# A change to a kernel

A Trainium2 kernel in raw Bass. Each change is traced through the code before it is run; then its result is given, and at the end why.

## The inputs

From the reference program:

~~~python
kernel_name = 'mk_adaln_d1_jaxref_r4_bd0e4c'
~~~

The reference program's inputs, by name, type and shape:

~~~text
L0_attn_hidden_states: float32 [4, 1024, 256]
L0_attn_Wq: float32 [256, 256]
L0_attn_Wk: float32 [256, 256]
L0_attn_Wv: float32 [256, 256]
L0_attn_Wg: float32 [256, 256]
L0_attn_Wo: float32 [256, 256]
L0_attn_lepe_w: float32 [256, 1, 5]
L0_attn_lepe_b: float32 [256]
L0_ffn_router_weight: float32 [32, 256]
L0_ffn_e_score_bias: float32 [32]
L0_ffn_gate_up_proj: float32 [32, 256, 256]
L0_ffn_down_proj: float32 [32, 256, 128]
L0_ffn_shared_gate_w: float32 [256, 256]
L0_ffn_shared_up_w: float32 [256, 256]
L0_ffn_shared_down_w: float32 [256, 256]
L0_c: float32 [4, 256]
L0_wmod: float32 [256, 1536]
~~~

## The kernel

This version passes the check below. Parts that the changes do not touch are left out, as marked.

~~~python
from contextlib import ExitStack
import numpy as np
import concourse.bass as bass
from concourse import mybir
F32 = mybir.dt.float32
I32 = mybir.dt.int32
U32 = mybir.dt.uint32
ALU = mybir.AluOpType
ACT = mybir.ActivationFunctionType
AX_X = mybir.AxisListType.X
PE, DVE, ACTE, SP = mybir.EngineType.PE, mybir.EngineType.DVE, mybir.EngineType.Activation, mybir.EngineType.SP
P = 128
B, S, D = 4, 1024, 256
H, DK = 8, 32
HW = DK // 2
C = D // P
# ... lines 17 to 19 left out
HALF = 512
HALVES = S // HALF
TPH = HALF // P
PAIRS = TILES // 2
T = B * S
# ... lines 25 to 27 left out
E, I, TOPK = 32, 128, 6
WCOLS = C * 2 * I + D
DOWN = C * 2 * I
# ... lines 31 to 36 left out
ROW = D + 2 * E
REGION = T + P
BLOCKS = T * TOPK // P + E
OUT_ROWS = TOPK * T
BUF = 8
# ... lines 42 to 45 left out
BY_DVE = [[k for k in range(TOPK) if k not in by_pe] for by_pe in BY_PE]
# ... lines 47 to 52 stand in the diff
BEFORE = 5
LAST, AMONG = [BEFORE], [BEFORE + 1, BEFORE + 2]
TAIL = [0, 1, 2, LAST[0], 3, 4] + AMONG
UNIT = PART // 2
UNITS = [(i, n) for i in AMONG for n in range(PART // UNIT)]
assert sorted(TAIL) == list(range(PARTS))
CLEAR = FIN - 1
FULL = (T - S) * TOPK // P - E
assert FULL == BLOCKS // 2 and FULL % UNROLL == 0
FIRST_UNIT = FULL // UNROLL - len(UNITS)
UNIT_LOADS = FIRST_UNIT * LAPS
def adaln_block_kernel(nc, x, w_q, w_k, w_v, w_g, w_o, lepe_w, lepe_b, w_router, e_bias, w_experts,
                       w_sg, w_su, w_sd, c_t, w_mod, rope_dim, consts, rank_consts, out):
    ctx = ExitStack()
    with ctx:
        def sb(name, shape, dt=F32):
            return ctx.enter_context(nc.sbuf_tensor(name, shape, dt))
        def psum(name, shape):
            return ctx.enter_context(nc.psum_tensor(name, shape, F32))
        def sem(name):
            return ctx.enter_context(nc.semaphore(name))
        rows = nc.dram_tensor("expert_rows", ((E + 1) * REGION, ROW), F32, kind="Internal").ap()
        h2_cols = nc.dram_tensor("h2_cols", (PARTS - 2, P, C, HALF), F32, kind="Internal").ap()
        outs = nc.dram_tensor("expert_outs", (OUT_ROWS, D), F32, kind="Internal").ap()
        ps_narrow = psum("ps_narrow", [P, 2, 512])
        ps_wide = psum("ps_wide", [P, 2, 2, 512])
        ps_kv = psum("ps_kv", [P, C, 512])
# ... lines 80 to 82 left out
        ident = cst[:, 0:P]
# ... lines 84 to 88 left out
        before = rcst[:, 0:P]
        ones = rcst[:, P:2 * P]
        base1 = rcst[:, 2 * P:2 * P + E]
        tok0 = rcst[:, 2 * P + E:2 * P + E + TILES]
        block_no = rcst[0:E, 2 * P + E + TILES:2 * P + E + TILES + FULL]
        ended = rcst[0:E, 2 * P + E + TILES + FULL:2 * P + E + TILES + 2 * FULL]
        pad_no = rcst[:, 2 * P + E + TILES + BLOCKS:2 * P + E + TILES + BLOCKS + 1]
        pad_row = sb("pad_row", [P, ROW])
        seen = sb("seen", [P, TILES + 1, E])
        ecol = sb("ecol", [E, 8])
        ecol_i = sb("ecol_i", [E, 4], I32)
        table = sb("table", [1, 2, BLOCKS], I32)
        pad_f = sb("pad_f", [1, E])
# ... lines 102 to 108 stand in the diff
            n = int(np.prod(shape))
            o = at[0] if overlay is None else overlay
            if overlay is None:
                at[0] += n
            assert o + n <= ARENA, (o, n)
            v = arena[0:rows_, o:o + n]
            if len(shape) == 2:
                v = v.rearrange("p (a b) -> p a b", a=shape[0])
            if len(shape) == 3:
                v = v.rearrange("p (a b c) -> p a b c", a=shape[0], b=shape[1])
            return v
        wall = take(E, WCOLS)
        wall_end = at[0]
        at[0] = 0
        fin = [[take(PART, D) for _ in range(TOPK)] for _ in range(FIN)]
        assert at[0] <= wall_end and CLEAR * PART * TOPK * D <= (E - 1) * WCOLS
        at[0] = 0
# ... lines 126 to 157 left out
        at[0] = max(at[0], wall_end)
# ... lines 159 to 162 left out
        yb_first = take(BUF, D, overlay=h2t_at)
# ... lines 164 to 166 left out
        wgu = take(4, DOWN, overlay=h2_at)
# ... lines 168 to 172 left out
        routing_at = at[0]
# ... lines 174 to 180 left out
        psm = take(TILES)
# ... lines 182 to 185 left out
        comb = take(TILES, E)
        counted_at = at[0]
        mask, planes, not_first = (take(TILES, E) for _ in range(3))
        slot8 = take(TILES, 8)
        tok = take(TILES)
        tab_of = [take(3, FULL, overlay=left_at, rows_=1), take(3, FULL, overlay=counted_at, rows_=1)]
# ... lines 192 to 201 stand in the diff
        ring_at = at[0]
        xb = take(BUF, ROW)
        hrow_even = take(TILES, ROW, overlay=ring_at)
        assert BUF == TILES
        at[0] = max(at[0], ring_at + 2 * C * HALF)
        hrows = [hrow_even, hrow_odd]
        LATE_AT = h1_at - C * HALF
# ... lines 209 to 223 stand in the diff
        shared_cols = [[i[:, c, :] for c in range(C)] if i is not None else in_two for i in shared_in]
        mid = ([late[0], late[2]] + [take(C, HALF, overlay=h2_at + i * C * HALF) for i in range(2)]
               + [tail_in[1], take(C, HALF, overlay=h2_at)])
        rope_rows = take(2, TILES, HW, overlay=rope_at)
        moments = take(TPH, 6, overlay=rope_at + 2 * TILES * HW)
        mean_var = take(TPH, 2, overlay=rope_at + 2 * TILES * HW + TPH * 6)
# ... lines 230 to 236 stand in the diff
        s_stored = sem("s_padding_block_and_h2_stored")
# ... lines 238 to 246 left out
        s_pad_row = sem("s_pad_row")
# ... lines 248 to 274 left out
        s_mask, s_rank, s_taken, s_slot = sem("s_chosen"), sem("s_ranked"), sem("s_ranks_taken"), sem("s_slots")
# ... lines 276 to 282 stand in the diff
        s_table = sem("s_table")
        s_xb = [sem(f"s_block_in{i}") for i in range(BUF)]
# ... lines 285 to 290 stand in the diff
        s_fin = [sem(f"s_outputs_in{i}") for i in range(PARTS)]
        s_fin_pe = [sem(f"s_outputs_in_for_tensor{i}") for i in range(PARTS)]
        s_acc, s_read, s_res = sem("s_planes_summed"), sem("s_planes_read"), sem("s_result")
        summed = [ps_narrow, ps_kv]
# ... lines 295 to 309 left out
        def out_banks(hf):
# ... lines 311 to 319 stand in the diff
                sp.dma_start(x2[:, hf * TPH:(hf + 1) * TPH, :], x_v[0][:, hf * TPH:(hf + 1) * TPH, :]).then_inc(s_x_first[hf], 16)
# ... lines 321 to 329 left out
            sp.wait_ge(s_pad_row, 1)
            sp.dma_start(rows[E * REGION:E * REGION + P, :], pad_row[:]).then_inc(s_stored, 16)
            def keep_h2(b):
                sp.wait_ge(s_h2t, (b + 1) * PAIRS)
                for hf in range(HALVES):
                    sp.dma_start(h2_cols[b * HALVES + hf], h2t[:, :, hf * HALF:(hf + 1) * HALF]).then_inc(s_stored, 16)
# ... lines 336 to 352 left out
            for e in range(EARLY):
                sp.dma_start(wall[:, e], w_experts[:, e]).then_inc(s_wall, 16)
            sp.wait_ge(s_x2, B * HALVES)
            for e in range(EARLY, E - LATE):
                sp.dma_start(wall[:, e], w_experts[:, e]).then_inc(s_wall, 16)
            sp.wait_ge(s_sd, 2)
            for e in range(E - LATE, E):
                sp.dma_start(wall[:, e], w_experts[:, e]).then_inc(s_wall, 16)
            def write_padding(e):
                first = nc.values_load(pad_at[0:1, e:e + 1], engines=(SP,), min_val=0, max_val=E * REGION - P,
                                       skip_runtime_bounds_check_because="an expert has no more rows than there are tokens")
                sp.dma_start(rows[bass.ds(first, P), :], pad_row[:]).then_inc(s_pad, 16)
            def first_row_of(j):
                return nc.values_load(table[0:1, 1, bass.ds(j, 1)], engines=(SP,), min_val=0, max_val=E * REGION,
                                      skip_runtime_bounds_check_because="rows are kept within the padding block when the table is made")
            def load_blocks(g, first_round):
# ... lines 369 to 376 stand in the diff
            first_padded = HALFWAY - -(-E // PADS)
            sp.wait_ge(s_table, 1)
# ... lines 379 to 381 left out
            for g in range(1, HALFWAY):
                load_blocks(g, False)
                if g == UNIT_LOADS:
                    sp.wait_ge(s_table, 3)
# ... lines 386 to 388 left out
                if 0 <= at_expert < E:
                    if at_expert == 0:
                        sp.wait_ge(s_table, 2)
                    for e in range(at_expert, min(at_expert + PADS, E)):
                        write_padding(e)
            sp.wait_ge(s_table, 3)
# ... lines 395 to 398 left out
            def load_ahead(u):
                sp.dma_start(xb_end[:, u, :], rows[bass.ds(first_row_of(BLOCKS - BUF + u), P), :]).then_inc(s_xb_end[u], 16)
# ... lines 401 to 403 left out
            for g in range(HALFWAY + 1, HALFWAY + 1 + BUF):
                load_blocks(g, False)
                load_ahead(g - HALFWAY - 1)
                if g == HALFWAY + 1:
                    sp.wait_ge(s_ud, len(UNITS))
# ... lines 409 to 412 left out
            def load_planes(n):
                if n >= FIN:
                    sp.wait_ge(s_res, n - FIN + 1)
                first = ORDER[TAIL[n]] * PART * P
# ... lines 417 to 419 left out
            for u in range(UNROLL):
                sp.wait_ge(s_put[u], written[u])
            for n in range(CLEAR):
# ... lines 423 to 429 stand in the diff
        def _(pool):
            last_row = nc.gpsimd.to_reg(E * REGION - 1)
            last_out = nc.gpsimd.to_reg(OUT_ROWS - 1)
# ... lines 433 to 437 left out
            def scatter_rows(b, first, end):
                for n in range(first, end):
                    scatter_row(b, n)
# ... lines 441 to 519 left out
            pool.wait_ge(s_sd, BEFORE - 1)
            scatter_rows(B - 1, 3, 6)
            pool.wait_ge(s_su, BEFORE)
            scatter_rows(B - 1, 6, 9)
# ... lines 524 to 539 stand in the diff
                    scatter_row(B - 1, n)
        @block.scalar
        def _(act):
# ... lines 543 to 546 left out
            def shared_silu(i):
                act.wait_ge(s_sg, i + 1)
                nc.scalar.activation(mid[i], ps_wide[:, 0], ACT.Silu).then_inc(s_sgs, 1)
# ... lines 550 to 729 left out
                    copy_h1(b + 1, 3)
# ... lines 731 to 772 stand in the diff
                act.dma_start(out_v[:, tiles, :], x2[:, tiles, :]).then_inc(s_out, 16)
# ... lines 774 to 778 left out
        def _(pe):
            mm = nc.tensor.matmul
# ... lines 781 to 799 left out
            def second_columns():
                for m in range(2 * C):
                    for c in range(C):
                        first = 3 * D + m * P
# ... lines 804 to 825 left out
            def shared_down(i):
                pe.wait_ge(s_sm, i + 1)
                if i:
                    pe.wait_ge(s_sx, i)
# ... lines 830 to 836 left out
            def shared_down_onto(i, into):
                pe.wait_ge(s_sm, i + 1)
                for t in range(PART):
                    for c in range(C):
                        last = mm(into[:, t // 2, (t % 2) * D:(t % 2 + 1) * D], mid[i][:, c, t * P:(t + 1) * P],
                                  wsd[:, c, :], start=False, stop=(t % 2 == 1 and c == C - 1))
# ... lines 843 to 866 stand in the diff
                def turn(src, ready, done, first, p):
                    pe.wait_ge(ready, first + p + 1)
# ... lines 869 to 872 left out
                    last.then_inc(done, 1)
# ... lines 874 to 887 left out
                def turn_rows(p):
# ... lines 889 to 894 left out
                    for i in range(2):
                        tok = slice((2 * p + i) * P, (2 * p + i + 1) * P)
# ... lines 897 to 900 left out
                def project_rows(w, lhs, hf, slot, done):
                    for i in range(TPH):
                        for c in range(C):
                            first = (hf * TPH + i) * P
# ... lines 905 to 957 left out
                if front:
# ... lines 959 to 1010 left out
                    else:
                        project(wg, h1t, 1, 1, s_gp)
# ... lines 1013 to 1021 stand in the diff
                    pe.wait_ge(s_taken, b)
                    pe.wait_ge(s_table, 1)
# ... lines 1024 to 1044 left out
                if front:
# ... lines 1046 to 1072 left out
                    nc.tensor.transpose(ps_wide[:, 0, 1, 0:P], rden, ident).then_inc(s_rdt, 1)
# ... lines 1074 to 1093 left out
                    pe.wait_ge(s_o, b * HALVES + 2)
# ... lines 1095 to 1124 stand in the diff
                if n:
# ... lines 1126 to 1137 stand in the diff
                    for c in range(C):
# ... lines 1139 to 1156 stand in the diff
            shared_gate(4)
# ... lines 1158 to 1180 stand in the diff
                shares = TAIL[n] in LAST
# ... lines 1182 to 1188 left out
                last.then_inc(s_acc, 1)
# ... lines 1190 to 1198 stand in the diff
                sum_planes(n)
        @block.vector
        def _(dve):
            v = nc.vector
            linked = [0]
            def link(ins):
                ins.then_inc(s_link, 1)
                linked[0] += 1
                dve.wait_ge(s_link, linked[0])
# ... lines 1208 to 1275 left out
            def body(b, front, back, follows):
# ... lines 1277 to 1341 left out
                def take_ranks():
                    dve.wait_ge(s_rank, b)
                    v.tensor_tensor(comb, ps_narrow[:, 1, 0:TILES * E].rearrange("p (t e) -> p t e", e=E),
                                    base1[:, None, :].to_broadcast(wide), ALU.add).then_inc(s_taken, 1)
                    dve.wait_ge(s_taken, b + 1)
                    link(v.tensor_tensor(comb, comb, mask, ALU.mult))
                def slots():
# ... lines 1349 to 1355 left out
                    v.tensor_scalar(slot_i[:, :, 0:TOPK], slot8[:, :, 0:TOPK], -1.0, None, ALU.add)
                    link(v.tensor_tensor(comb, prob, mask, ALU.mult))
                    link(v.tensor_reduce(psm, comb, AX_X, ALU.add))
                def rows_of_slots():
# ... lines 1360 to 1369 stand in the diff
                    for j in taps:
                        for c in range(C):
                            last = v.scalar_tensor_tensor(lepe[:, c], vt[:, c, j:j + S], lw[:, c, j:j + 1], lepe[:, c],
                                                          ALU.mult, ALU.add)
# ... lines 1374 to 1388 left out
                def spread_rden():
                    dve.wait_ge(s_rdt, b + 1)
                    v.tensor_tensor(rden_x, ps_wide[0:TILES * H, 0, 1:2, 0:P].to_broadcast([TILES * H, TILES, P]),
                                    tile_mask[:, :, None].to_broadcast([TILES * H, TILES, P]), ALU.mult).then_inc(s_rdx, 1)
                def close_o(hf):
# ... lines 1394 to 1400 left out
                    v.tensor_tensor(num[:, hf], num[:, hf], gt[:, :, hf * HALF:(hf + 1) * HALF], ALU.mult).then_inc(s_o, 1)
                def gate_projection():
                    v.tensor_tensor(wo_g, wo, mod_row[:, b:b + 1, 0, :].to_broadcast([P, C, D]), ALU.mult).then_inc(s_wg, 1)
                def sum_v():
                    dve.wait_ge(s_tap, b + 1)
                    v.tensor_tensor(vsum, vsum_h[:, :, 0], vsum_h[:, :, 1], ALU.add).then_inc(s_vsum, 1)
                wide = [P, TILES, E]
                first = b == 0
                hurry, tabled = front and back, front and back and not follows
                if first:
                    rotate(0, 0, 1)
# ... lines 1412 to 1419 stand in the diff
                    dve.wait_ge(s_qk, 2)
# ... lines 1421 to 1433 left out
                elif hurry:
# ... lines 1435 to 1452 left out
                    spread_rden()
# ... lines 1454 to 1460 stand in the diff
                    softmax()
# ... lines 1462 to 1468 left out
                if front:
                    close_o(0)
                    close_o(1)
                    if hurry:
# ... lines 1473 to 1490 stand in the diff
                    v.tensor_tensor(ecol[:, 4:5], ecol[:, 3:4], ecol[:, 2:3], ALU.subtract).then_inc(s_nb, 1)
                else:
                    v.tensor_copy(ecol[:, 0:1], ei[:, 1:2]).then_inc(s_nb, 1)
# ... lines 1494 to 1509 stand in the diff
                    v.tensor_scalar(ecol[:, 6:7], ecol[:, 2:3], -1.0, None, ALU.mult)
# ... lines 1511 to 1537 stand in the diff
                by_tile = ps_kv[:, 0].rearrange("p (t d) -> p t d", d=D)
                first_tile = ORDER[i] * PART + at * UNIT
# ... lines 1540 to 1581 stand in the diff
                for k in BY_DVE[n][1:]:
                    link(v.tensor_tensor(f[0], f[0], f[k], ALU.add))
            def close(n):
# ... lines 1585 to 1587 left out
                v.tensor_tensor(f[0], f[0], summed[n % 2][:].rearrange("p a (t d) -> p (a t) d", d=D), ALU.add).then_inc(s_read, 1)
                dve.wait_ge(s_read, n + 1)
                link(v.tensor_tensor(f[0], f[0], gate_of(ORDER[TAIL[n]]), ALU.mult))
                v.tensor_tensor(part, part, f[0], ALU.add).then_inc(s_res, 1)
# ... lines 1592 to 1652 left out
~~~

## The check

Each version is built for the chip and then run in the instruction-level simulator with its race detector on. The run must end, and the outputs must be finite and agree with the reference within bounds. A version can fail by a data race, a semaphore race, a deadlock, NaN or inf, wrong values, a read of memory that it has not written, or a refusal by the build. The simulator fills memory that was never written with NaN and refuses most reads of bytes that still belong to an earlier tile. The race detector takes semaphore waits and drains, with what follows from them, as order. Queue order serves between TensorE's matmuls and transposes, except in the row-tile case below; on another engine it does not order a compute instruction's write after an earlier compute instruction's read, whatever the distance. It also counts as data races, when nothing orders them, two engines on one PSUM bank and 32-partition quadrant, reads included; two matmuls from different row tiles of one tiling mode into one bank and quadrant; and two Pool instructions in which different Q7 cores both read or both write the same 16 partitions, the cores being counted from each operand's start partition. A wait on an engine's compute instruction covers its earlier compute instructions. Most reads of SBUF or PSUM bytes last written under another tensor's name are refused, padding included.

## Change 1, to the kernel above

~~~diff
--- before.py
+++ after.py
@@ -47,6 +47,12 @@
 EVERY = 3
 LAPS = 2
 UNROLL = LAPS * BUF
+DUO = 2
+DUOS = BLOCKS // DUO
+DUOS_OF = UNROLL // DUO
+AT_ONCE = 8
+OUTS = UNROLL - 2
+METAS = UNROLL + BUF
 PART = TPH
 PARTS = NT // PART
 ORDER = [0, 1, PARTS - 2, PARTS - 1] + list(range(2, PARTS - 2))
@@ -102,7 +108,7 @@
         pad_at = sb("pad_at", [1, E], I32)
         put_f = sb("put_f", [1, UNROLL])
         put_at = sb("put_at", [1, 2, UNROLL], I32)
-        ARENA = 40576
+        ARENA = 40544
         arena = sb("arena", [P, ARENA])
         at = [0]
         def take(*shape, overlay=None, rows_=P):
@@ -192,10 +198,10 @@
         started = take(FULL, overlay=counted_at + 3 * FULL, rows_=E)
         assert left_at + 3 * FULL <= left_at + TILES * (E + 2) + TILES * 8
         routing_end, at[0] = at[0], routing_at
-        xbt = take(2, C * P)
-        hsil = take(2, P)
-        hmid = take(2, P)
-        at[0] = max(at[0], routing_end, routing_at + 4 * C * P + C * HALF + C * UNIT * P)
+        xbt = take(2, DUO * C * P)
+        hid = take(2, DUO * P)
+        blocks_end = at[0]
+        at[0] = max(at[0], routing_end, blocks_end + C * HALF)
         wsg = take(C, D)
         wsu = take(C, D)
         wsd = take(C, D)
@@ -209,15 +215,14 @@
         LATE = E - LATE_AT // WCOLS
         late = [take(C, HALF, overlay=LATE_AT + i * C * HALF) for i in range(3)]
         xb_end = take(BUF, ROW, overlay=hrow_at)
-        in_ranks = take(C, HALF, overlay=routing_at + 4 * C * P)
-        assert routing_at + 4 * C * P + C * HALF <= routing_end
+        in_ranks = take(C, HALF, overlay=blocks_end)
         tail_at = at[0]
         tail_in = [take(C, HALF) for _ in range(2)]
-        yb_second = take(BUF, D, overlay=tail_at)
-        yb = [(yb_second if u // BUF else yb_first)[:, u % BUF, :] for u in range(UNROLL)]
+        yb_second = take(OUTS - BUF, D, overlay=tail_at)
+        yb = [(yb_second if u // BUF else yb_first)[:, u % BUF, :] for u in range(OUTS)]
         rope_at = at[0]
         in_rope = take(HALF)
-        unit_mid = take(C, UNIT * P, overlay=routing_at + 4 * C * P + C * HALF)
+        unit_mid = take(C, UNIT * P, overlay=tail_at + (OUTS - BUF) * D)
         in_two = [rcst[:, 0:HALF], in_rope]
         shared_in = ([late[2], late[1]] + [h2t[:, :, hf * HALF:(hf + 1) * HALF] for hf in range(HALVES)]
                      + [tail_in[0], in_ranks, in_ranks, None])
@@ -230,7 +235,8 @@
         slots_i = [sb(f"slot_i{n}", [P, TILES, TOPK], U32) for n in range(2)]
         spare_v, spare_a = sb("spare_v", [P, 1]), sb("spare_a", [P, 4])
         s_spare = sem("s_spare_zeroed")
-        dest = sb("dest", [P, UNROLL], U32)
+        meta = sb("meta", [P, METAS, 2])
+        meta_i = meta[:].bitcast(U32)
         s_w_mod, s_w_proj, s_w = sem("s_modulation_in"), sem("s_projections_in"), sem("s_weights_in")
         s_x_first, s_x_rest = [sem(f"s_x_first_in{hf}") for hf in range(HALVES)], sem("s_x_rest_in")
         s_w_gates, s_xhat_v = sem("s_gates_in"), sem("s_xhat_by_vector")
@@ -276,7 +282,7 @@
         s_sg, s_sgs = sem("s_shared_gate"), sem("s_shared_silu")
         s_su, s_sm = sem("s_shared_up"), sem("s_shared_mid")
         s_sd, s_sx = sem("s_shared_down"), sem("s_shared_added")
-        s_ug, s_us = sem("s_unit_gate_up"), sem("s_unit_silu")
+        s_ug, s_us, s_uu = sem("s_unit_gate"), sem("s_unit_silu"), sem("s_unit_up")
         s_um, s_ud, s_ux = sem("s_unit_mid"), sem("s_unit_down"), sem("s_unit_added")
         s_cnt, s_nb, s_end, s_cmp, s_find = (sem("s_counted"), sem("s_blocks_of"), sem("s_ends"), sem("s_compared"),
                                              sem("s_found"))
@@ -285,6 +291,7 @@
         s_xb_end = [sem(f"s_last_block_in{i}") for i in range(BUF)]
         s_xbt, s_xbc = sem("s_block_transposed"), sem("s_block_copied")
         s_gu, s_hs, s_hm = sem("s_gate_up"), sem("s_silu"), sem("s_mid")
+        s_meta = sem("s_weights_and_rows_kept")
         s_wgu = sem("s_block_weights_copied")
         s_y, s_yc = sem("s_down"), sem("s_down_weighted")
         s_put = [sem(f"s_outputs_put{i}") for i in range(UNROLL)]
@@ -311,9 +318,15 @@
             return ps_kv[:] if hf else ps_wide[:, 0]
         def row_bank(p):
             return ps_narrow[:, 1 if p in (0, 3) else 0]
-        def expert_of(engine, j):
-            return nc.values_load(table[0:1, 0, bass.ds(j, 1)], engines=(engine,), min_val=0, max_val=E - 1,
-                                  skip_runtime_bounds_check_because="the table's experts are kept under E when it is made")
+        def experts_from(engine, j):
+            return nc.values_load_multi_w_load_instructions(
+                table[0:1, 0, j:j + AT_ONCE], engines=(engine,), min_val=0, max_val=E - 1,
+                skip_runtime_bounds_check_because="the table's experts are kept under E when it is made")[1]
+        def unit_at(p):
+            n = p // DUOS_OF - FIRST_UNIT
+            return n if 0 <= n < len(UNITS) else None
+        def gate_up_bank(p):
+            return ps_kv[:, 1] if p % 3 == 2 else ps_wide[:, 0, p % 3]
         @block.sync
         def _(sp):
             for hf in range(HALVES):
@@ -369,8 +382,8 @@
                 for u in range(BUF):
                     j = g * BUF + u
                     at_row = first_row_of(j)
-                    if not first_round:
-                        sp.wait_ge(s_yc, j - BUF + 1)
+                    if not first_round and u % DUO == 0:
+                        sp.wait_ge(s_meta, (j - BUF) // DUO + 1)
                     sp.dma_start(xb[:, u, :], rows[bass.ds(at_row, P), :]).then_inc(s_xb[u], 16)
             HALFWAY = FULL // BUF
             PADS = 3
@@ -423,7 +436,7 @@
                 load_planes(n)
             for u in range(UNROLL):
                 sp.wait_ge(s_put[u], 16 * ROUNDS // LAPS)
-            sp.wait_ge(s_y, BLOCKS)
+            sp.wait_ge(s_y, DUOS)
             for n in range(CLEAR, PARTS):
                 load_planes(n)
         @block.gpsimd
@@ -524,16 +537,14 @@
             pool.wait_ge(s_sd, BEFORE)
             scatter_rows(B - 1, 9, 11)
             pool.wait_ge(s_gu, 1)
-            scatter_rows(B - 1, 11, 12)
+            scatter_rows(B - 1, 11, 14)
             pool.wait_ge(s_gu, 2)
-            scatter_rows(B - 1, 12, 14)
-            pool.wait_ge(s_gu, 4)
             scatter_rows(B - 1, 14, AHEAD)
             for j in range(BLOCKS):
                 u = j % UNROLL
                 pool.wait_ge(s_yc, j + 1)
-                nc.gpsimd.indirect_dma_start(outs, bass.IndirectOffsetOnAxis(ap=dest[:, u:u + 1], axis=0),
-                                             yb[u], None, bounds_check=last_out,
+                nc.gpsimd.indirect_dma_start(outs, bass.IndirectOffsetOnAxis(ap=meta_i[:, j % METAS, 1:2], axis=0),
+                                             yb[j % OUTS], None, bounds_check=last_out,
                                              oob_is_err=False).then_inc(s_put[u], 16)
                 n = AHEAD + j // EVERY
                 if j % EVERY == EVERY - 1 and n < TILES * TOPK:
@@ -731,42 +742,40 @@
             rounds(act, body)
             for i in range(2, BEFORE):
                 shared_silu(i)
-            def copy_block(j, u):
-                act.wait_ge(s_xbt, j + 1)
-                nc.scalar.copy(xbt[:, u % 2, :], ps_narrow[:, u % 2, 0:C * P]).then_inc(s_xbc, 1)
-            def silu(j, u):
-                act.wait_ge(s_gu, j + 1)
-                nc.scalar.activation(hsil[:, u % 2, :], ps_wide[:, 0, u % 2, 0:P], ACT.Silu).then_inc(s_hs, 1)
-            def copy_weights(j, u):
-                e = expert_of(ACTE, j)
-                return nc.scalar.copy(wgu[:, u % 4:u % 4 + 1, :], wall[:, bass.ds(e, 1), 0:DOWN])
+            def copy_rows_of(p):
+                act.wait_ge(s_xbt, p + 1)
+                nc.scalar.copy(xbt[:, p % 2, :], ps_narrow[:, p % 2]).then_inc(s_xbc, 1)
+            def silu(p):
+                if p < 2:
+                    act.wait_ge(s_gu, p + 1)
+                else:
+                    act.wait_ge(s_y, p - 1)
+                nc.scalar.activation(hid[:, p % 2, :], gate_up_bank(p)[:, 0:DUO * P], ACT.Silu).then_inc(s_hs, 1)
+            expert = {}
+            def copy_weights(p):
+                for j in range(p * DUO, (p + 1) * DUO):
+                    if j % AT_ONCE == 0:
+                        expert.update(zip(range(j, j + AT_ONCE), experts_from(ACTE, j)))
+                    last = nc.scalar.copy(wgu[:, j % 4:j % 4 + 1, :], wall[:, bass.ds(expert[j], 1), 0:DOWN])
+                return last
             def unit_silu(n):
                 act.wait_ge(s_ug, n + 1)
                 nc.scalar.activation(unit_mid, ps_kv[:, 0].rearrange("p (c n) -> p c n", c=C), ACT.Silu).then_inc(s_us, 1)
-            def steps(g, last, with_unit=False):
-                for u in range(UNROLL):
-                    j = g * UNROLL + u
-                    if not (last and u == UNROLL - 1):
-                        copy_block(j + 1, u + 1)
-                    if not (last and u >= UNROLL - 3):
-                        copy_weights(j + 3, u + 3)
-                    silu(j, u)
-                    if u == 7 and with_unit:
-                        unit_silu(g - FIRST_UNIT)
-            G = BLOCKS // UNROLL
             act.wait_ge(s_slot, B + 1)
-            copy_block(0, 0)
             act.wait_ge(s_wall, 16 * E)
             act.wait_ge(s_sd, 4)
-            copy_weights(0, 0).then_inc(s_wgu, 1)
-            copy_weights(1, 1)
-            copy_weights(2, 2)
-            steps(0, False)
-            for g in range(1, G // 2):
-                steps(g, False, g >= FIRST_UNIT)
-            for g in range(G // 2, G - 1):
-                steps(g, False)
-            steps(G - 1, True)
+            copy_weights(0).then_inc(s_wgu, 1)
+            copy_rows_of(0)
+            copy_weights(1)
+            copy_rows_of(1)
+            for p in range(DUOS):
+                if p + 2 < DUOS:
+                    act.wait_ge(s_xbt, p + 3)
+                    copy_weights(p + 2)
+                    copy_rows_of(p + 2)
+                silu(p)
+                if unit_at(p) is not None and p % DUOS_OF == 1:
+                    unit_silu(unit_at(p))
             def put_out(n):
                 act.wait_ge(s_res, n + 1)
                 tiles = slice(ORDER[TAIL[n]] * PART, (ORDER[TAIL[n]] + 1) * PART)
@@ -843,24 +852,24 @@
                 return last
             def count(late_half, ps):
                 pe.wait_ge(s_slot, B + late_half)
-                last = mm(ps[0:E, 1, 0:1], seen[:, 0, :], ones[:, 0:1], start=True, stop=True)
+                last = mm(ps[0:E, 0:1], seen[:, 0, :], ones[:, 0:1], start=True, stop=True)
                 if late_half:
-                    last = mm(ps[0:1, 1, E:2 * E], ones[:, 0:1], seen[:, 0, :], start=True, stop=True)
+                    last = mm(ps[0:1, E:2 * E], ones[:, 0:1], seen[:, 0, :], start=True, stop=True)
                 last.then_inc(s_cnt, 1)
             def starts(late_half, ps):
                 pe.wait_ge(s_nb, late_half + 1)
-                last = mm(ps[0:E, 1, 1:2], before[0:E, 0:E], ecol[:, 4 * late_half:4 * late_half + 1], start=True, stop=True)
+                last = mm(ps[0:E, 1:2], before[0:E, 0:E], ecol[:, 4 * late_half:4 * late_half + 1], start=True, stop=True)
                 if late_half:
-                    last = mm(ps[0:1, 1, 2:3], ones[0:E, 0:1], ecol[:, 4:5], start=True, stop=True)
+                    last = mm(ps[0:1, 2:3], ones[0:E, 0:1], ecol[:, 4:5], start=True, stop=True)
                 last.then_inc(s_end, 1)
             def find(late_half, ps):
                 pe.wait_ge(s_cmp, late_half + 1)
-                mm(ps[0:1, 1, P:P + FULL], ones[0:E, 0:1], ended, start=True, stop=True)
+                mm(ps[0:1, P:P + FULL], ones[0:E, 0:1], ended, start=True, stop=True)
                 if late_half:
-                    mm(ps[0:1, 1, 2 * P:2 * P + FULL], ecol[:, 3:4], ended, start=True, stop=False)
-                    last = mm(ps[0:1, 1, 2 * P:2 * P + FULL], ecol[:, 6:7], started, start=False, stop=True)
+                    mm(ps[0:1, 2 * P:2 * P + FULL], ecol[:, 3:4], ended, start=True, stop=False)
+                    last = mm(ps[0:1, 2 * P:2 * P + FULL], ecol[:, 6:7], started, start=False, stop=True)
                 else:
-                    last = mm(ps[0:1, 1, 2 * P:2 * P + FULL], ecol[:, 0:1], ended, start=True, stop=True)
+                    last = mm(ps[0:1, 2 * P:2 * P + FULL], ecol[:, 0:1], ended, start=True, stop=True)
                 last.then_inc(s_find, 1)
             def body(b, front, back, follows):
                 a = b - 1
@@ -1013,9 +1022,9 @@
                         second_columns()
                 if not front:
                     shared_gate(0)
-                    starts(0, ps_narrow)
+                    starts(0, ps_narrow[:, 1])
                     shared_up(0)
-                    find(0, ps_narrow)
+                    find(0, ps_narrow[:, 1])
                     shared_gate(1)
                     shared_down(0)
                     pe.wait_ge(s_rdx, b)
@@ -1095,30 +1104,51 @@
                     project_out(1)
                     if tabled:
                         pe.wait_ge(s_hrow, 1 + a * PAIRS + PAIRS)
-                        count(0, ps_narrow)
+                        count(0, ps_narrow[:, 1])
             rounds(pe, body)
-            def turn_block(n, u, ends):
-                if ends:
-                    pe.wait_ge(s_xb_end[u], 16)
-                else:
-                    pe.wait_ge(s_xb[u], (n + 1) * 16)
-                rows_in = xb_end if ends else xb
-                for c in range(C):
-                    last = nc.tensor.transpose(ps_narrow[:, u % 2, c * P:(c + 1) * P], rows_in[:, u, c * P:(c + 1) * P], ident)
+            def turn_blocks(p):
+                for i in range(DUO):
+                    j = p * DUO + i
+                    u, ends = j % BUF, j >= BLOCKS - BUF
+                    if ends:
+                        pe.wait_ge(s_xb_end[u], 16)
+                    else:
+                        pe.wait_ge(s_xb[u], (j // BUF + 1) * 16)
+                    rows_in = xb_end if ends else xb
+                    for c in range(C):
+                        last = nc.tensor.transpose(ps_narrow[:, p % 2, (i * C + c) * P:(i * C + c + 1) * P],
+                                                   rows_in[:, u, c * P:(c + 1) * P], ident)
                 last.then_inc(s_xbt, 1)
-            def gate_up(j, u):
-                pe.wait_ge(s_xbc, j + 1)
-                for half in range(2):
+            def gate_up(p):
+                pe.wait_ge(s_xbc, p + 1)
+                bank = gate_up_bank(p)
+                for i in range(DUO):
+                    for half in range(2):
+                        for c in range(C):
+                            first = c * 2 * I + half * I
+                            last = mm(bank[:, (half * DUO + i) * P:(half * DUO + i + 1) * P],
+                                      wgu[:, (p * DUO + i) % 4, first:first + I],
+                                      xbt[:, p % 2, (i * C + c) * P:(i * C + c + 1) * P], start=(c == 0), stop=(c == C - 1))
+                if p < 2:
+                    last.then_inc(s_gu, 1)
+            expert = {}
+            def down(p):
+                pe.wait_ge(s_hm, p + 1)
+                for i in range(DUO):
+                    j = p * DUO + i
+                    if j % AT_ONCE == 0:
+                        expert.update(zip(range(j, j + AT_ONCE), experts_from(PE, j)))
+                    last = mm(ps_wide[:, 1, p % 2, i * D:(i + 1) * D], hid[:, p % 2, i * P:(i + 1) * P],
+                              wall[:, bass.ds(expert[j], 1), DOWN:DOWN + D], start=True, stop=True)
+                last.then_inc(s_y, 1)
+            def unit_side(w, n, done):
+                i, at = UNITS[n]
+                for m in range(C):
                     for c in range(C):
-                        first = c * 2 * I + half * I
-                        last = mm(ps_wide[:, 0, u % 2, half * P:(half + 1) * P], wgu[:, u % 4, first:first + I],
-                                  xbt[:, u % 2, c * P:(c + 1) * P], start=(c == 0), stop=(c == C - 1))
-                last.then_inc(s_gu, 1)
-            def down(j, e, u):
-                pe.wait_ge(s_hm, j + 1)
-                mm(ps_wide[:, 1, u % 2, 0:D], hmid[:, u % 2, :], wall[:, bass.ds(e, 1), DOWN:DOWN + D],
-                   start=True, stop=True).then_inc(s_y, 1)
-            def unit_gate_up(n):
+                        last = mm(ps_kv[:, 0, m * UNIT * P:(m + 1) * UNIT * P], w[:, c, m * P:(m + 1) * P],
+                                  shared_cols[i][c][:, at * UNIT * P:(at + 1) * UNIT * P], start=(c == 0), stop=(c == C - 1))
+                last.then_inc(done, 1)
+            def unit_gate(n):
                 i, at = UNITS[n]
                 if at == 0:
                     pe.wait_ge(s_h2p[i], 16 * C if shared_in[i] is None else 16)
@@ -1126,12 +1156,10 @@
                     pe.wait_ge(s_ux, n)
                 else:
                     pe.wait_ge(s_table, 3)
-                for a, w in enumerate((wsg, wsu)):
-                    for m in range(C):
-                        for c in range(C):
-                            last = mm(ps_kv[:, a, m * UNIT * P:(m + 1) * UNIT * P], w[:, c, m * P:(m + 1) * P],
-                                      shared_cols[i][c][:, at * UNIT * P:(at + 1) * UNIT * P], start=(c == 0), stop=(c == C - 1))
-                last.then_inc(s_ug, 1)
+                unit_side(wsg, n, s_ug)
+            def unit_up(n):
+                pe.wait_ge(s_us, n + 1)
+                unit_side(wsu, n, s_uu)
             def unit_down(n):
                 pe.wait_ge(s_um, n + 1)
                 for t in range(UNIT):
@@ -1139,18 +1167,6 @@
                         last = mm(ps_kv[:, 0, t * D:(t + 1) * D], unit_mid[:, c, t * P:(t + 1) * P], wsd[:, c, :],
                                   start=(c == 0), stop=(c == C - 1))
                 last.then_inc(s_ud, 1)
-            def steps(g, first, last, with_unit=False):
-                for u in range(UNROLL):
-                    j = g * UNROLL + u
-                    if not (last and u == UNROLL - 1):
-                        turn_block(g * LAPS + (u + 1) // BUF, (u + 1) % BUF, last and u + 1 >= UNROLL - BUF)
-                    gate_up(j, u)
-                    if u or not first:
-                        down(j - 1, expert_of(PE, j - 1), (u - 1) % 2)
-                    if u == 6 and with_unit:
-                        unit_gate_up(g - FIRST_UNIT)
-                    if u == 10 and with_unit:
-                        unit_down(g - FIRST_UNIT)
             shared_gate(3)
             shared_down(2)
             shared_up(3)
@@ -1158,23 +1174,29 @@
             shared_down(3)
             shared_up(4)
             shared_down(4)
-            turn_block(0, 0, False)
+            turn_blocks(0)
             pe.wait_ge(s_wall, 16 * E)
             pe.wait_ge(s_wgu, 1)
-            G = BLOCKS // UNROLL
-            steps(0, True, False)
-            pe.wait_ge(s_sx, BEFORE)
-            count(1, ps_kv)
-            for g in range(1, G // 2):
-                steps(g, False, False, g >= FIRST_UNIT)
-                if g == 1:
-                    starts(1, ps_kv)
-                if g == 2:
-                    find(1, ps_kv)
-            for g in range(G // 2, G - 1):
-                steps(g, False, False)
-            steps(G - 1, False, True)
-            down(BLOCKS - 1, expert_of(PE, BLOCKS - 1), (BLOCKS - 1) % 2)
+            turn_blocks(1)
+            for p in range(DUOS):
+                if p == 2:
+                    pe.wait_ge(s_sx, BEFORE)
+                gate_up(p)
+                if p + 2 < DUOS:
+                    turn_blocks(p + 2)
+                if p >= 2:
+                    down(p - 2)
+                at, n = p % DUOS_OF, unit_at(p)
+                if n is not None and at == 1:
+                    unit_gate(n)
+                if n is not None and at == 3:
+                    unit_up(n)
+                if n is not None and at == 5:
+                    unit_down(n)
+                if at == DUOS_OF - 1 and p < 3 * DUOS_OF:
+                    (count, starts, find)[p // DUOS_OF](1, ps_kv[:, 0])
+            down(DUOS - 2)
+            down(DUOS - 1)
             def sum_planes(n):
                 if n >= 2:
                     pe.wait_ge(s_read, n - 1)
@@ -1190,9 +1212,9 @@
             def shared_gate_up(i):
                 shared_gate(i)
                 shared_up(i)
-            pe.wait_ge(s_xbc, BLOCKS)
+            pe.wait_ge(s_xbc, DUOS)
             sum_planes(0)
-            pe.wait_ge(s_hm, BLOCKS)
+            pe.wait_ge(s_hm, DUOS)
             pe.wait_ge(s_yc, BLOCKS)
             shared_gate_up(LAST[0])
             for n in range(1, PARTS):
@@ -1360,10 +1382,11 @@
                     hrow = hrows[a % 2]
                     link(v.tensor_scalar(psm, psm, NORM_MIN, None, ALU.max))
                     link(v.reciprocal(psm, psm))
-                    v.tensor_tensor(hrow[:, :, D:D + E], comb, psm[:, :, None].to_broadcast(wide), ALU.mult)
+                    pairs = hrow[:, :, D:ROW].rearrange("p t (e n) -> p t e n", n=2)
+                    v.tensor_tensor(pairs[:, :, :, 0], comb, psm[:, :, None].to_broadcast(wide), ALU.mult)
                     link(v.tensor_tensor_scan(planes.rearrange("p t e -> p (t e)"), not_first.rearrange("p t e -> p (t e)"),
                                               mask.rearrange("p t e -> p (t e)"), 0.0, ALU.mult, ALU.add))
-                    link(v.scalar_tensor_tensor(hrow[:, :, D + E:ROW], planes, float(T), tok[:, :, None].to_broadcast(wide),
+                    link(v.scalar_tensor_tensor(pairs.bitcast(U32)[:, :, :, 1], planes, float(T), tok[:, :, None].to_broadcast(wide),
                                                 ALU.mult, ALU.add))
                     v.tensor_scalar(tok, tok, float(S), None, ALU.add).then_inc(s_slot, 1)
                 def convolve(taps):
@@ -1412,8 +1435,8 @@
                     dve.wait_ge(s_rope, 1)
                     rotate(0, 1, 2)
                     dve.wait_ge(s_w, WAIT_W)
-                    v.tensor_scalar(pad_row[:, D + E:ROW], pad_no.to_broadcast([P, E]), float(OUT_ROWS - T), None,
-                                    ALU.add).then_inc(s_pad_row, 1)
+                    v.tensor_scalar(pad_row[:, D:ROW].rearrange("p (e n) -> p e n", n=2).bitcast(U32)[:, :, 1],
+                                    pad_no.to_broadcast([P, E]), float(OUT_ROWS - T), None, ALU.add).then_inc(s_pad_row, 1)
                     for t in range(TILES):
                         v.tensor_scalar(tok[:, t:t + 1], tok0[:, 0:1], float(PART), float(t // PART * PART * P + t % PART - T),
                                         ALU.mult, ALU.add)
@@ -1454,7 +1477,7 @@
                     slots()
                 else:
                     shared_mid(0)
-                    make_table(0, ps_narrow)
+                    make_table(0, ps_narrow[:, 1])
                     dve.wait_ge(s_squares[1], b)
                     inverse_roots(SECOND_AT, SECOND_AT + 1)
                     shared_add(0)
@@ -1473,18 +1496,18 @@
                         rows_of_slots()
                     add_o(0)
                     if tabled:
-                        count_blocks(0, ps_narrow)
+                        count_blocks(0, ps_narrow[:, 1])
                     add_o(1)
                     if tabled:
-                        compare_blocks(0, ps_narrow)
+                        compare_blocks(0, ps_narrow[:, 1])
             def count_blocks(late_half, ps):
                 dve.wait_ge(s_cnt, late_half + 1)
                 ei = ecol_i[:, 2 * late_half:2 * late_half + 2]
                 if late_half:
                     v.tensor_scalar(put_f[:], block_no[0:1, 0:UNROLL], -1.0, float(FULL + UNROLL - 1), ALU.mult, ALU.add)
-                    link(v.tensor_tensor(pad_f[:], ps[0:1, 1, E:2 * E], base1[0:1, :], ALU.add))
+                    link(v.tensor_tensor(pad_f[:], ps[0:1, E:2 * E], base1[0:1, :], ALU.add))
                     v.tensor_scalar(pad_at[:], pad_f[:], -1.0, None, ALU.add).then_inc(s_table, 1)
-                link(v.tensor_scalar(ei[:, 0:1], ps[0:E, 1, 0:1], float(P - 1 if late_half else 0), None, ALU.add))
+                link(v.tensor_scalar(ei[:, 0:1], ps[0:E, 0:1], float(P - 1 if late_half else 0), None, ALU.add))
                 link(v.tensor_scalar(ei[:, 1:2], ei[:, 0:1], P.bit_length() - 1, None, ALU.arith_shift_right))
                 if late_half:
                     link(v.tensor_copy(ecol[:, 3:4], ei[:, 1:2]))
@@ -1494,16 +1517,16 @@
             def compare_blocks(late_half, ps):
                 dve.wait_ge(s_end, late_half + 1)
                 if late_half:
-                    v.tensor_scalar(put_at[:, 0, :], put_f[:], ps[0:1, 1, 2:3], None, ALU.add)
-                    link(v.tensor_copy(ecol[:, 7:8], ps[0:E, 1, 1:2]))
+                    v.tensor_scalar(put_at[:, 0, :], put_f[:], ps[0:1, 2:3], None, ALU.add)
+                    link(v.tensor_copy(ecol[:, 7:8], ps[0:E, 1:2]))
                     v.tensor_scalar(put_at[:, 1, :], put_at[:, 0, :], UNROLL.bit_length() - 1, 4, ALU.arith_shift_right,
                                     ALU.logical_shift_left)
                     link(v.tensor_tensor(ecol[:, 5:6], ecol[:, 7:8], ecol[:, 4:5], ALU.add))
                     v.tensor_scalar(started, block_no, ecol[:, 7:8], None, ALU.is_ge)
                     v.tensor_scalar(ended, block_no, ecol[:, 5:6], None, ALU.is_ge).then_inc(s_cmp, 1)
                 else:
-                    link(v.tensor_tensor(ecol[:, 1:2], ps[0:E, 1, 1:2], ecol[:, 0:1], ALU.add))
-                    link(v.tensor_scalar(ecol[:, 2:3], ps[0:E, 1, 1:2], -1.0, float(FULL), ALU.mult, ALU.add))
+                    link(v.tensor_tensor(ecol[:, 1:2], ps[0:E, 1:2], ecol[:, 0:1], ALU.add))
+                    link(v.tensor_scalar(ecol[:, 2:3], ps[0:E, 1:2], -1.0, float(FULL), ALU.mult, ALU.add))
                     v.tensor_scalar(ended, block_no, ecol[:, 1:2], None, ALU.is_ge).then_inc(s_cmp, 1)
                     link(v.tensor_scalar(ecol[:, 2:3], ecol[:, 2:3], 0.0, None, ALU.max))
                     link(v.tensor_tensor(ecol[:, 2:3], ecol[:, 2:3], ecol[:, 0:1], ALU.min))
@@ -1511,27 +1534,39 @@
             def make_table(late_half, ps):
                 dve.wait_ge(s_find, late_half + 1)
                 tab_f, to = tab_of[late_half], slice(late_half * FULL, (late_half + 1) * FULL)
-                f_e, f_before = ps[0:1, 1, P:P + FULL], ps[0:1, 1, 2 * P:2 * P + FULL]
+                f_e, f_before = ps[0:1, P:P + FULL], ps[0:1, 2 * P:2 * P + FULL]
                 v.tensor_scalar(table[:, 0, to], f_e, float(E - 1), None, ALU.min)
                 link(v.scalar_tensor_tensor(tab_f[:, 0, :], f_before, -1.0, block_no[0:1, :], ALU.mult, ALU.add))
                 link(v.tensor_scalar(tab_f[:, 1, :], tab_f[:, 0, :], float(P), None, ALU.mult))
                 link(v.scalar_tensor_tensor(tab_f[:, 2, :], f_e, float(REGION), tab_f[:, 1, :], ALU.mult, ALU.add))
                 v.tensor_scalar(table[:, 1, to], tab_f[:, 2, :], float(E * REGION), None, ALU.min).then_inc(s_table, 1)
             rounds(dve, body)
-            def middle(j, u):
-                dve.wait_ge(s_hs, j + 1)
-                v.tensor_tensor(hmid[:, u % 2, :], hsil[:, u % 2, :], ps_wide[:, 0, u % 2, P:2 * P], ALU.mult).then_inc(s_hm, 1)
-            def weigh(j, e, n, u, ends):
-                rows_in = xb_end if ends else xb
-                if not (isinstance(n, int) and n == 0):
-                    dve.wait_ge(s_put[u], n * 16)
-                v.tensor_copy(dest[:, u:u + 1], rows_in[:, u % BUF, bass.ds(e + D + E, 1)])
-                dve.wait_ge(s_y, j + 1)
-                v.tensor_scalar(yb[u], ps_wide[:, 1, u % 2, 0:D], rows_in[:, u % BUF, bass.ds(e + D, 1)], None,
-                                ALU.mult).then_inc(s_yc, 1)
+            def middle(p):
+                dve.wait_ge(s_hs, p + 1)
+                v.tensor_tensor(hid[:, p % 2, :], hid[:, p % 2, :], gate_up_bank(p)[:, DUO * P:2 * DUO * P],
+                                ALU.mult).then_inc(s_hm, 1)
+            expert = {}
+            def keep_meta(p, alone_in):
+                for j in range(p * DUO, (p + 1) * DUO):
+                    if j % AT_ONCE == 0:
+                        expert.update(zip(range(j, j + AT_ONCE), experts_from(DVE, j)))
+                    if alone_in:
+                        dve.wait_ge(s_xb[j % BUF], 16)
+                    rows_in = xb_end if j >= BLOCKS - BUF else xb
+                    last = v.tensor_scalar(meta_i[:, j % METAS, :],
+                                           rows_in[:, j % BUF, bass.ds(expert[j] * 2 + D, 2)].bitcast(U32), 0, None, ALU.bitwise_or)
+                last.then_inc(s_meta, 1)
+            def weigh(p):
+                dve.wait_ge(s_y, p + 1)
+                for j in range(p * DUO, (p + 1) * DUO):
+                    if j >= OUTS:
+                        old = j - OUTS
+                        dve.wait_ge(s_put[old % UNROLL], (old // UNROLL + 1) * 16)
+                    v.tensor_scalar(yb[j % OUTS], ps_wide[:, 1, p % 2, j % DUO * D:(j % DUO + 1) * D], meta[:, j % METAS, 0:1],
+                                    None, ALU.mult).then_inc(s_yc, 1)
             def unit_multiply(n):
-                dve.wait_ge(s_us, n + 1)
-                v.tensor_tensor(unit_mid, unit_mid, ps_kv[:, 1].rearrange("p (c n) -> p c n", c=C), ALU.mult).then_inc(s_um, 1)
+                dve.wait_ge(s_uu, n + 1)
+                v.tensor_tensor(unit_mid, unit_mid, ps_kv[:, 0].rearrange("p (c n) -> p c n", c=C), ALU.mult).then_inc(s_um, 1)
             def unit_add(n):
                 i, at = UNITS[n]
                 dve.wait_ge(s_ud, n + 1)
@@ -1540,42 +1575,30 @@
                 part = x2[:, first_tile:first_tile + UNIT, :]
                 link(v.tensor_tensor(by_tile, by_tile, gate_of(ORDER[i])[:, 0:UNIT, :], ALU.mult))
                 v.tensor_tensor(part, part, by_tile, ALU.add).then_inc(s_ux, 1)
-            def steps(g, first, last, with_unit=False):
-                expert = {}
-                if not first:
-                    expert[-1] = expert_of(DVE, g * UNROLL - 1)
-                for u in range(UNROLL):
-                    j = g * UNROLL + u
-                    expert[u] = expert_of(DVE, j)
-                    middle(j, u)
-                    if u:
-                        weigh(j - 1, expert[u - 1], g, u - 1, last and u - 1 >= UNROLL - BUF)
-                    elif not first:
-                        weigh(j - 1, expert[-1], g - 1, UNROLL - 1, False)
-                    if u == 8 and with_unit:
-                        unit_multiply(g - FIRST_UNIT)
-                    if u == 12 and with_unit:
-                        unit_add(g - FIRST_UNIT)
-                return expert
-            G = BLOCKS // UNROLL
             shared_add(2)
             shared_mid(3)
             shared_add(3)
             shared_mid(4)
             shared_add(4)
-            steps(0, True, False)
-            count_blocks(1, ps_kv)
-            for g in range(1, G // 2):
-                steps(g, False, False, g >= FIRST_UNIT)
-                if g == 1:
-                    compare_blocks(1, ps_kv)
-                if g == 2:
-                    make_table(1, ps_kv)
-            dve.wait_ge(s_table, 3)
-            for g in range(G // 2, G - 1):
-                steps(g, False, False)
-            expert = steps(G - 1, False, True)
-            weigh(BLOCKS - 1, expert[UNROLL - 1], G - 1, UNROLL - 1, True)
+            keep_meta(0, True)
+            keep_meta(1, True)
+            for p in range(DUOS):
+                if p >= 2:
+                    weigh(p - 2)
+                middle(p)
+                if p == FULL // DUO - 2:
+                    dve.wait_ge(s_table, 3)
+                if p + 2 < DUOS:
+                    keep_meta(p + 2, p < 2)
+                at, n = p % DUOS_OF, unit_at(p)
+                if n is not None and at == 4:
+                    unit_multiply(n)
+                if n is not None and at == 6:
+                    unit_add(n)
+                if at == DUOS_OF - 1 and p < 3 * DUOS_OF:
+                    (count_blocks, compare_blocks, make_table)[p // DUOS_OF](1, ps_kv[:, 0])
+            weigh(DUOS - 2)
+            weigh(DUOS - 1)
             def add_planes(n):
                 dve.wait_ge(s_fin[n], 16 * len(BY_DVE[n]))
                 f = fin[n % FIN]
~~~

### Trace

1. Hunks in diff order.
 - Constants: DUO=2, DUOS=112, DUOS_OF=8, AT_ONCE=8, OUTS=14, METAS=24 (BLOCKS=224, FULL=112, UNROLL=16, BUF=8, FIRST_UNIT=3).
 - ARENA drops 32 words. `xbt` and `hid` hold two duos each, `in_ranks` and `unit_mid` move, and `yb_second` shrinks.
 - `dest` becomes `meta` [P,24,2]. New semaphores are `s_uu` and `s_meta`.
 - `experts_from` loads eight table entries at once. `gate_up_bank` gives `ps_wide[:,0,0]`, `ps_wide[:,0,1]` and `ps_kv[:,1]`.
 - SP: the reload of `xb` waits on `s_meta` instead of `s_yc`, and a tail wait becomes `s_y` ≥ DUOS.
 - Pool: the scatter schedule moves, and the put reads `meta_i` and `yb[j % OUTS]`.
 - ACT, PE and DVE loops are rebuilt per duo. `ps` arguments lose one index.
 - Row tails and `pad_row` become (weight, U32 row) pairs.

2. Space. `dest` was 16·4 = 64 B per partition and `meta` is 24·2·4 = 192 B. ARENA gives back 32·4 = 128 B, so the total is unchanged. `unit_mid` starts at tail_at + 6·256 = +1536 and takes 2·2·128 = 512, so it ends at +2048, exactly the end of `tail_in`. It is clear of `yb_second`. The full arena sum needs left-out lines.

3. Does the pair layout lose order or dtype? `pairs[:, :, :, 0]` is followed by a linked scan, whose wait covers the earlier write. The U32 half goes to the other words. Columns of unchosen experts may hold a negative number before conversion, but `keep_meta` takes only `expert[j] * 2 + D`, the chosen pair. `meta_i` is filled with `bitwise_or` 0 on U32, and the Trainium skill says raw-bit mode passes 32-bit patterns intact. The line that first fills `pad_row` is left out.

4. Gate/up banks, p=0,1,2,3: ps_wide 0, ps_wide 1, ps_kv 1, ps_wide 0. Can `gate_up(3)` overwrite bank 0 before `middle(0)` reads it? PE ran `down(0)` at p=2, with `pe.wait_ge(s_hm, p + 1)` = 1, and `middle(0)` follows `silu(0)`. `gate_up(2)` enters ps_kv after `pe.wait_ge(s_sx, BEFORE)`. These are ordered.

5. `silu(p)` for p≥2 waits `s_y` ≥ p-1, that is `down(p-2)`. PE issues `gate_up(p)` before `down(p-2)`, and TensorE matmuls complete in program order by the Trainium skill. So the bank is full, and `hid[p % 2]` has been read.

6. `ps_narrow`: `turn_blocks(p+2)` follows `gate_up(p)`, which waited `s_xbc` ≥ p+1, so the ACT copy of the same bank is over. `xbt` and `wgu`: ACT waits `s_xbt` ≥ p+3, signalled after `gate_up(p)` on PE. Four `wgu` slots serve two duos, so the reuse is safe.

7. `ps_wide[:, 1, p % 2]`: `down(2)` at p=4 needs `s_hm` ≥ 3 from `middle(2)`. At DVE trip 2, `weigh(0)` precedes `middle(2)`, and a wait covers earlier instructions, so `weigh(0)` has read the bank.

8. `meta` and `yb`. At trip p, `keep_meta(p+2)` writes blocks 2p+4 and 2p+5, whose slots held 2p-20 and 2p-19. `weigh(p-2)` has already waited for puts of 2p-18 and 2p-17 and, in earlier trips, for those two. `yb[j % 14]` waits for the put of j-14. `weigh` reads `meta` after an `s_y` that descends from a `middle` issued after `keep_meta`. This is ordered.

9. `xb` reuse, the moved wait: `sp.wait_ge(s_meta, (j - BUF) // DUO + 1)`. `xb[:, u]` has two readers, DVE `keep_meta` and PE `turn_blocks`. Does `s_meta` stand for both?
 - Middle trip: block 48 reloads slot 0 after block 40 (duo 20), so it needs `s_meta` ≥ 21. `keep_meta(20)` follows `middle(18)`, hence `silu(18)`, hence ACT's `act.wait_ge(s_xbt, p + 3)` = 21. `turn_blocks(20)` is done.
 - q=2: `keep_meta(2, True)` follows `middle(0)`, so `s_xbt` ≥ 3. Covered.
 - Last ring loads use the same chain, and the final eight blocks use `xb_end`.

10. q=0 and q=1 differ: `keep_meta(0, True)` and `keep_meta(1, True)` stand before the loop, before any `middle`. Their only new wait is `dve.wait_ge(s_xb[j % BUF], 16)`, the arrival of the block. `last.then_inc(s_meta, 1)` follows the copies. So `s_meta` reaches 1 and 2 with nothing from `turn_blocks`.

11. Could a DVE predecessor carry the transposes? `shared_add(4)` comes just before, and its body is left out. On PE, `shared_down(4)` precedes `turn_blocks(0)`, and `turn_blocks(1)` also waits `pe.wait_ge(s_wall, 16 * E)` and `pe.wait_ge(s_wgu, 1)`. Completion of `shared_down(4)` says nothing about later transposes. ACT's copies for duos 0 and 1 wait on `s_xbt`, but DVE takes no ACT signal from these copies or later before `keep_meta(1)`.

12. On SP, the loop's first call is `load_blocks(1, False)`. Blocks 8 and 9 wait `s_meta` ≥ 1, then `sp.dma_start(xb[:, u, :], ...)` overwrites slots 0 and 1. Blocks 10 and 11 wait ≥ 2 and overwrite slots 2 and 3. PE reads those slots in `turn_blocks(0)` and `turn_blocks(1)` after `s_xb` ≥ 16, which the first load meets. No printed edge runs from these transposes to the reload. Lines 379-381 lie between `s_table` and the loop and are not shown. The removed wait `s_yc` ≥ j-BUF+1 did carry the edge: weighted output, down, mid, gate/up, copy, transpose.

13. The write against the read is therefore unordered. Were the DMA early, the PE would transpose block 8 in place of block 0. Even when the transposes happen to run first, for this pair the detector accepts only semaphore waits and drains, with what follows from them, as order.

14. Remaining places. Units: gate at step 1, `unit_silu`, then `unit_up` after `s_us` on the same bank ps_kv 0, `unit_multiply` after `s_uu`, down at step 5, add at step 6. This is ordered. Late table: `count`, `starts` and `find` run at p=7, 15, 23 on ps_kv bank 0, before the first unit at p=25. DVE waits `s_table` ≥ 3 at p=54, before `keep_meta(56)` reads entry 112. No cycle appears: at p=23 PE needs only blocks to 51, and SP stops after 55 for `s_table` ≥ 3.

15. Weighing. Build and space look sound. The fault met first is the reload of `xb` for blocks 8 to 11 against the first two duos' transposes, unordered on every schedule by the printed lines. A data race is forecast. The doubt is the unseen SP lines.

Verdict before the run: it fails with a data race (chance of passing: 8 in 100).

### Result

The version failed with a data race.

~~~text
RaceCondition: Single-core race (core 0)
WRITE(arena) without proper synchronization with prior op READ(arena) which is PE instruction #849, but this WRITE is only synchronized with PE instructions through #848. The current op is SDMA packets on HWDGE queue of SP (qSPDynamicHW) engines 0,1,2,3,4,5,6,7,8,9,10,11,12,13,14,15 (#73 on engine 0).
Prior Instruction I-7446 :  PE Matmult wait:S[s_block_in0]>=16 out=[dt.float32@ps_narrow_set:[[1024, 128], [1, 128]]] in=[dt.float32@cst_set:[[524, 128], [1, 128]], dt.float32@arena_set+35424:[[40544, 128], [1, 128]]] start_tensor_calc=True stop_tensor_calc=True is_transpose=True tile_size=(128, 128) tile_position=(0, 0) 
Current Instruction I-203 :  SP DMACopy out=[dt.float32@arena_set+35424:[[40544, 128], [1, 320]], R64[SP_bcreg0_lo:SP_bcreg0_hi]] in=[dt.float32@expert_rows_set:R[SP_tmp_201][[320, 128], [1, 320]], R64[SP_bcreg0_lo:SP_bcreg0_hi]] queue=qSPDynamicHW mode=Copy oob_is_err=True cce_op=AluOpType.bypass single_packet=False ant_dge_precooked=True  update:S[s_block_in0]+=16
~~~

## Trying a fix

Steps 9 to 13 found this fault. PE Matmult I-7446 is a transpose reading `xb` slot 0 after `s_block_in0` >= 16; SP DMACopy I-203 reloads that slot at arena offset 35424. Its `s_meta` wait orders PE only through #848, and the read is #849.

~~~diff
--- before.py
+++ after.py
@@ -385,4 +385,5 @@
                     if not first_round and u % DUO == 0:
                         sp.wait_ge(s_meta, (j - BUF) // DUO + 1)
+                        sp.wait_ge(s_xbt, (j - BUF) // DUO + 1)
                     sp.dma_start(xb[:, u, :], rows[bass.ds(at_row, P), :]).then_inc(s_xb[u], 16)
             HALFWAY = FULL // BUF
~~~

SP now takes both readers of a duo directly, so blocks 8 to 11 wait for `s_xbt` of 1 and 2. For later duos the count is already implied. No cycle arises, since transposes of a duo need only blocks of that duo or earlier. The risk is a second fault behind this one: `xbt` and `hid` now take 1536 words from `routing_at` where 1024 were taken, beside `tab_of[1]` and `started`, whose start rests on left-out lines. Chance of passing: 77 in 100.

The patched version passed the check.

The run confirms that the added `s_xbt` wait closes the race and that no second fault stops this version in the check; it was not run on a chip. The larger `xbt` and `hid` raised no report, which settles the forecast's doubt about left-out lines. The patch cures the fault. Blocks 8 to 11 give up only a reload ahead of their slots' transposes; for later duos the wait repeats order already held.

## Why change 1 failed

The deciding rule comes from the check: the reload's write needs order, by semaphore waits or drains, after every earlier reader, and `s_meta` speaks only for DVE in the first two duos. Before the change `s_yc` stood behind both readers.

A chip is exposed too: engines synchronize only through semaphores, by the Trainium skill, so PE could transpose block 8 for block 0 (not run).

The trace in hindsight. The forecast was right. Steps 10 to 12 decided it, and they hold. Step 11 rested on the left-out body of `shared_add(4)`, and step 12 on left-out SP lines; the message settles both for slot 0. Slots 1 to 3 are not in the message, though the printed code gives them the same gap. Step 9's claim that later duos are covered holds by the printed code, through `middle`; the patched version's run does not test it, because its new wait stands before every reload in `load_blocks` that waits on `s_meta`. The trace named no second fault, and the run showed none.

To carry over. When a buffer's reuse wait moves to an earlier semaphore, check that it still follows every reader of the buffer, and test the prologue trips apart from the steady loop, where another wait may carry the order.
